# A change to a kernel

A Trainium2 kernel in raw Bass. Each change is traced through the code before it is run; then its result is given, and at the end why.

## The inputs

From the reference program:

~~~python
kernel_name = 'mk_gnn_preln_d2_gnn_r8_118a41'
~~~

The reference program's inputs, by name, type and shape:

~~~text
x: float32 [12500, 128]
src: int32 [200000]
dst: int32 [200000]
edge_attr_50: float32 [200000, 50]
L0_gnn_W_rel: float32 [128, 128]
L0_gnn_W_root: float32 [128, 128]
L0_gnn_b_rel: float32 [128]
L1_gnn_We1: float32 [50, 128]
L1_gnn_be1: float32 [128]
L1_gnn_We2: float32 [128, 128]
L1_gnn_be2: float32 [128]
L1_gnn_Wn1: float32 [128, 128]
L1_gnn_bn1: float32 [128]
L1_gnn_Wn2: float32 [128, 128]
L1_gnn_bn2: float32 [128]
~~~

## The kernel

This version passes the check below.

~~~python
from contextlib import ExitStack
import concourse.bass as bass
from concourse import mybir
F32 = mybir.dt.float32
I32 = mybir.dt.int32
ALU = mybir.AluOpType
ACT = mybir.ActivationFunctionType
AX = mybir.AxisListType
P = 128
N_NODES = 12500
N_EDGES = 200000
D = 128
D_EDGE = 50
EPS = 1e-5
TB = 4
BLOCK = TB * P
N_BLOCKS = -(-N_EDGES // BLOCK)
U = 17
ITERS = N_BLOCKS // U
assert ITERS * U == N_BLOCKS
GROUPS = -(-N_NODES // BLOCK)
N_PAD = GROUPS * BLOCK
BLOCKS_PAD = 512
BASE_MAX = N_PAD - P
HALF = 9
EF_BLOCKS = 3
EF_GROUPS = -(-U // EF_BLOCKS)
assert EF_GROUPS % 2 == 0
LATE = GROUPS - (ITERS - 1)
LATE_STEPS = -(-GROUPS // LATE)
assert LATE > 0 and BASE_MAX > N_NODES and LATE * LATE_STEPS - GROUPS < LATE
def build(nc, x, src_cols, dst_cols, dst_blocks, ef_blocks, w_rel_t, w_root_t, b_rel, we1, be1, we2, be2,
          wn1, bn1, wn2, bn2, out):
    h1_rows = nc.dram_tensor("h1_rows", (N_PAD, D), F32, kind="Internal").ap()
    y_rows = nc.dram_tensor("y_rows", (N_PAD, D), F32, kind="Internal").ap()
    lo_dram = nc.dram_tensor("lo_dram", (P, BLOCKS_PAD // P), I32, kind="Internal").ap()
    hi_dram = nc.dram_tensor("hi_dram", (P, BLOCKS_PAD // P), I32, kind="Internal").ap()
    def node_group(rows, g):
        return rows.rearrange("(g t p) f -> g p t f", t=TB, p=P)[bass.ds(g, 1)].rearrange("g p t f -> p (g t) f")
    with ExitStack() as ctx:
        def sb(name, shape, dt=F32):
            return ctx.enter_context(nc.sbuf_tensor(name, shape, dt))
        def bank(name):
            return ctx.enter_context(nc.psum_tensor(name, [P, TB * P], F32))
        def sem(name):
            return ctx.enter_context(nc.semaphore(name))
        agg = [sb("agg0", [P, N_PAD]), sb("agg1", [P, N_PAD])]
        rows = sb("rows", [P, U, TB, D])
        onehot = sb("onehot", [P, 2, TB, P])
        idx = sb("idx", [P, U * TB], I32)
        dst_sb = sb("dst_sb", [P, N_BLOCKS, TB], I32)
        dst_rel = sb("dst_rel", [P, N_BLOCKS, TB])
        blk_sb = agg[1][:, 0:BLOCKS_PAD // P * BLOCK].bitcast(I32).rearrange("p (c e) -> p c e", e=BLOCK)
        lo_sb = sb("lo_sb", [P, BLOCKS_PAD // P], I32)
        hi_sb = sb("hi_sb", [P, BLOCKS_PAD // P], I32)
        base_all = sb("base_all", [P, BLOCKS_PAD], I32)
        hi_row = sb("hi_row", [1, BLOCKS_PAD], I32)
        base_row = sb("base_row", [1, BLOCKS_PAD], I32)
        diff_row = sb("diff_row", [1, BLOCKS_PAD], I32)
        due_row = sb("due_row", [1, N_BLOCKS], I32)
        span = sb("span", [1, 2], I32)
        plan = sb("plan", [1, 2], I32)
        iota_i = sb("iota_i", [P, P], I32)
        part_i = sb("part_i", [P, 1], I32)
        iota_f = sb("iota_f", [P, P])
        part_f = sb("part_f", [P, 1])
        ident = sb("ident", [P, P])
        eps = sb("eps", [P, 1])
        w_rel_sb, w_root_sb = sb("w_rel_sb", [D, D]), sb("w_root_sb", [D, D])
        we1_sb, we2_sb = sb("we1_sb", [D_EDGE, D]), sb("we2_sb", [D, D])
        wn1_sb, wn2_sb = sb("wn1_sb", [D, D]), sb("wn2_sb", [D, D])
        be1_col, bn1_col = sb("be1_col", [D, 1]), sb("bn1_col", [D, 1])
        b_rel_all, be2_all, bn2_all = sb("b_rel_all", [P, D]), sb("be2_all", [P, D]), sb("bn2_all", [P, D])
        e_stats, e_mv = sb("e_stats", [P, U, TB, 6]), sb("e_mv", [P, U, TB, 2])
        e_std, e_rstd, e_shift = sb("e_std", [P, U, TB]), sb("e_rstd", [P, U, TB]), sb("e_shift", [P, U, TB])
        n_stats, n_mv = sb("n_stats", [P, LATE, TB, 6]), sb("n_mv", [P, LATE, TB, 2])
        n_std, n_rstd = sb("n_std", [P, LATE, TB]), sb("n_rstd", [P, LATE, TB])
        n_shift = sb("n_shift", [P, LATE, TB])
        xs, ys = sb("xs", [P, LATE, TB, D]), sb("ys", [P, LATE, TB, D])
        def node_sets(name, k):
            return [sb(name, [P, TB, D])[:, :, :]] + [rows[:, (LATE - 1) * k + r, :, :] for r in range(LATE - 1)]
        def flat(sets):
            return [s.rearrange("p t f -> p (t f)") for s in sets]
        hs, h1s = node_sets("hs", 0), node_sets("h1s", 1)
        hT, aggT = flat(node_sets("hT", 2)), flat(node_sets("aggT", 3))
        ef = [sb("ef_a", [D_EDGE, EF_BLOCKS, BLOCK]), sb("ef_b", [D_EDGE, EF_BLOCKS, BLOCK])]
        hidden = sb("hidden", [P, 2, BLOCK])
        iota_ps = bank("iota_ps")
        seg = [bank("seg_a"), bank("seg_b")]
        hid_ps, ew_ps = bank("hid_ps"), bank("ew_ps")
        node_t, node_o = [bank("node_t"), hid_ps, ew_ps], [bank("node_o"), *seg]
        assert LATE <= 3
        s_idx_a, s_idx_b = sem("s_idx_a"), sem("s_idx_b")
        s_dst, s_blk, s_lo_out, s_hi_out = sem("s_dst"), sem("s_blk"), sem("s_lo_out"), sem("s_hi_out")
        s_lohi, s_lohi_back = sem("s_lohi"), sem("s_lohi_back")
        s_wts = sem("s_wts")
        s_iota, s_const, s_setup, s_plan = sem("s_iota"), sem("s_const"), sem("s_setup"), sem("s_plan")
        s_ident, s_pass = sem("s_ident"), sem("s_pass")
        s_rows = [[sem(f"s_rows{l}_{u}") for u in range(U)] for l in range(2)]
        s_seg = [sem("s_seg_done0"), sem("s_seg_done1")]
        s_acc = [sem("s_acc_done0"), sem("s_acc_done1")]
        s_onehot = [sem("s_onehot0"), sem("s_onehot1")]
        s_bn, s_recip, s_add = sem("s_bn"), sem("s_recip"), sem("s_add")
        s_stats, s_std, s_shift, s_h = sem("s_stats"), sem("s_std"), sem("s_shift"), sem("s_h")
        s_ef = [sem("s_ef_a"), sem("s_ef_b")]
        s_hid, s_silu, s_ew, s_msg = sem("s_hid_done"), sem("s_silu"), sem("s_ew_done"), sem("s_msg")
        s_nx, s_nh, s_nhT, s_nT, s_nbias = sem("s_nx"), sem("s_nh"), sem("s_nhT"), sem("s_nT"), sem("s_nbias")
        s_nx1 = sem("s_nx1")
        s_nbn, s_nstats = [sem("s_nbn0"), sem("s_nbn1")], [sem("s_nstats0"), sem("s_nstats1")]
        s_nstd, s_nrecip = [sem("s_nstd0"), sem("s_nstd1")], [sem("s_nrecip0"), sem("s_nrecip1")]
        s_nshift = [sem("s_nshift0"), sem("s_nshift1")]
        s_no, s_nh1, s_ny, s_h1_out, s_y_out = sem("s_no"), sem("s_nh1"), sem("s_ny"), sem("s_h1_out"), sem("s_y_out")
        s_my, s_mhid, s_msilu, s_mo, s_mbias = sem("s_my"), sem("s_mhid"), sem("s_msilu"), sem("s_mo"), sem("s_mbias")
        s_mout, s_out = sem("s_mout"), sem("s_out")
        block = ctx.enter_context(nc.Block())
        N_WTS = 11
        def done(i, u):
            return i * U + (U + u + 1)
        def slot_free(i, u, slots):
            if u >= slots:
                return done(i, u - slots)
            return done(i, max(v for v in range(U) if v % slots == u % slots) - U)
        def hold(eng, s, value):
            eng.wait_ge(s, value)
            eng.nop(nofuse=True)
        def load_plan(eng):
            eng.wait_ge(s_plan, 1)
            passes = eng.value_load(plan[0:1, 0:1], min_val=1, max_val=-(-N_PAD // P) + 1)
            n_late = eng.value_load(plan[0:1, 1:2], min_val=1, max_val=LATE_STEPS)
            return passes, n_late
        def loop_group(it):
            return (it + (GROUPS - 1)) % GROUPS
        def late_groups(j):
            return [(j * LATE + (GROUPS - LATE + r)) % GROUPS for r in range(LATE)]
        def side_by_side(updates):
            for u in sorted(updates[0]):
                for steps in updates:
                    steps[u]()
        def updates(passes, n_late):
            return passes * ITERS + n_late * LATE
        @block.sync
        def _(sp):
            def load_idx(it, first, last, s):
                sp.dma_start(idx[:, first * TB:last * TB],
                             src_cols[:, bass.ds(it * (U * TB) + first * TB, (last - first) * TB)]).then_inc(s, 16)
            load_idx(0, 0, HALF, s_idx_a)
            load_idx(0, HALF, U, s_idx_b)
            sp.dma_start(blk_sb[:, :, :], dst_blocks.rearrange("p (c e) -> p c e", e=BLOCK)).then_inc(s_blk, 16)
            sp.dma_start(dst_sb[:, :, :], dst_cols.rearrange("p (k t) -> p k t", t=TB)).then_inc(s_dst, 16)
            sp.wait_ge(s_lohi, 2)
            sp.dma_start(lo_dram, lo_sb[:, :]).then_inc(s_lo_out, 16)
            sp.dma_start(hi_dram, hi_sb[:, :]).then_inc(s_hi_out, 16)
            lo_row = lo_dram.rearrange("p c -> (p c)").rearrange("(a k) -> a k", a=1)
            sp.wait_ge(s_lo_out, 16)
            sp.dma_start(base_row[:, :], lo_row).then_inc(s_lohi_back, 16)
            sp.dma_start(base_all[:, :], lo_row.to_broadcast([P, BLOCKS_PAD])).then_inc(s_lohi_back, 16)
            sp.wait_ge(s_hi_out, 16)
            sp.dma_start(hi_row[:, :], hi_dram.rearrange("p c -> (p c)").rearrange("(a k) -> a k", a=1)
                         ).then_inc(s_lohi_back, 16)
            for dst, w in ((w_rel_sb, w_rel_t), (w_root_sb, w_root_t), (we1_sb, we1), (we2_sb, we2),
                           (wn1_sb, wn1), (wn2_sb, wn2), (be1_col, be1), (bn1_col, bn1)):
                sp.dma_start(dst[:, :], w).then_inc(s_wts, 16)
            for dst, b in ((b_rel_all, b_rel), (be2_all, be2), (bn2_all, bn2)):
                sp.dma_start(dst[:, :], b.to_broadcast([P, D])).then_inc(s_wts, 16)
            passes, n_late = load_plan(sp)
            def node_x(groups, n):
                hold(sp, s_ny, n + 1)
                for r, g in enumerate(groups):
                    sp.dma_start(xs[:, r, :, :], node_group(x, g)).then_inc(s_nx, 16)
            with sp.Fori(0, passes) as p:
                with sp.Fori(0, ITERS) as it:
                    i = p * ITERS + it
                    node_x([loop_group(it)], i)
                    for u in range(HALF):
                        hold(sp, s_rows[0][u], i * (16 * TB) + 16 * TB)
                    load_idx(it + 1, 0, HALF, s_idx_a)
                    for u in range(HALF, U):
                        hold(sp, s_rows[0][u], i * (16 * TB) + 16 * TB)
                    load_idx(it + 1, HALF, U, s_idx_b)
            with sp.Fori(0, n_late) as j:
                node_x(late_groups(j), passes * ITERS + j * LATE)
            hold(sp, s_y_out, updates(passes, n_late) * 16)
            def node_y(groups, n):
                hold(sp, s_mout, n + 1)
                for r, g in enumerate(groups):
                    sp.dma_start(ys[:, r, :, :], node_group(y_rows, g)).then_inc(s_my, 16)
            with sp.Fori(0, passes) as p:
                with sp.Fori(0, ITERS) as it:
                    i = p * ITERS + it
                    for u in range(U):
                        g, blocks = u // EF_BLOCKS, min(EF_BLOCKS, U - u)
                        if u % EF_BLOCKS == 0:
                            hold(sp, s_hid, done(i, u - EF_BLOCKS - 1) if g else done(i, EF_BLOCKS * (EF_GROUPS - 1) - 1 - U))
                            sp.dma_start(ef[g % 2][:, 0:blocks, :],
                                         ef_blocks[bass.ds(it * U + u, blocks)].rearrange("k c e -> c k e")
                                         ).then_inc(s_ef[g % 2], 16)
                        if u == 3:
                            node_y([loop_group(it)], i)
                        if u == HALF + EF_BLOCKS:
                            for v in range(HALF):
                                hold(sp, s_rows[1][v], i * (16 * TB) + 16 * TB)
                            load_idx(it + 1, 0, HALF, s_idx_a)
                    for v in range(HALF, U):
                        hold(sp, s_rows[1][v], i * (16 * TB) + 16 * TB)
                    load_idx(it + 1, HALF, U, s_idx_b)
            with sp.Fori(0, n_late) as j:
                node_y(late_groups(j), passes * ITERS + j * LATE)
        @block.gpsimd
        def _(pool):
            nc.gpsimd.iota(iota_i[:, :], pattern=[[1, P]], base=0, channel_multiplier=0)
            nc.gpsimd.iota(part_i[:, :], pattern=[[0, 1]], base=0, channel_multiplier=1)
            nc.gpsimd.iota(due_row[:, :], pattern=[[BLOCK, ITERS], [0, U]], base=0,
                           channel_multiplier=0).then_inc(s_iota, 1)
            passes_so_far = pool.alloc_register("passes_so_far")
            pool.reg_mov(passes_so_far, 1)
            def gather(layer, table, i, loads_before):
                for u in range(U):
                    if u == 0:
                        hold(pool, s_idx_a, (loads_before + i) * 16 + 16)
                    if u == HALF:
                        hold(pool, s_idx_b, (loads_before + i) * 16 + 16)
                    hold(pool, s_seg[layer], slot_free(i, u, U))
                    for t in range(TB):
                        j = u * TB + t
                        pool.indirect_dma_start(
                            out=rows[:, u, t, :], out_offset=None, in_=table,
                            in_offset=bass.IndirectOffsetOnAxis(ap=idx[:, j:j + 1], axis=0),
                        ).then_inc(s_rows[layer][u], 16)
            with pool.Fori(0, passes_so_far) as p:
                with pool.Fori(0, ITERS) as it:
                    gather(0, x, p * ITERS + it, 0)
                hold(pool, s_plan, 1)
                pool.reg_load(passes_so_far, plan[0:1, 0:1])
            passes, n_late = load_plan(pool)
            hold(pool, s_h1_out, updates(passes, n_late) * 16)
            hold(pool, s_ny, updates(passes, n_late) + 1)
            with pool.Fori(0, passes) as p:
                with pool.Fori(0, ITERS) as it:
                    gather(1, h1_rows, p * ITERS + it, passes * ITERS)
        @block.tensor
        def _(pe):
            pe.sem_inc(s_seg[0], U)
            pe.sem_inc(s_seg[1], U)
            pe.sem_inc(s_hid, U)
            pe.sem_inc(s_ew, U)
            passes, n_late = load_plan(pe)
            pe.wait_ge(s_wts, 16 * N_WTS)
            pe.wait_ge(s_ident, 1)
            def segment_sum(layer, i, u):
                pe.wait_ge(s_acc[layer], slot_free(i, u, 2))
                for t in range(TB):
                    mm = pe.matmul(seg[u % 2][:, 0:P], rows[:, u, t, :], onehot[:, u % 2, t, :],
                                   start=(t == 0), stop=(t == TB - 1))
                mm.then_inc(s_seg[layer], 1)
            def node_update0(n, r):
                def transpose():
                    pe.wait_ge(s_nh, n + 1)
                    for t in range(TB):
                        tr = pe.transpose(node_t[r][:, t * P:(t + 1) * P], hs[r][:, t, :], ident[:, :])
                    tr.then_inc(s_nhT, 1)
                def product():
                    pe.wait_ge(s_nT, n + 1)
                    for t in range(TB):
                        o = node_o[r][:, t * D:(t + 1) * D]
                        pe.matmul(o, hT[r][:, t * P:(t + 1) * P], w_root_sb[:, :], start=True, stop=False)
                        mm = pe.matmul(o, aggT[r][:, t * P:(t + 1) * P], w_rel_sb[:, :], start=False, stop=True)
                    mm.then_inc(s_no, 1)
                return {7: transpose, 9: product}
            with pe.Fori(0, passes) as p:
                with pe.Fori(0, ITERS) as it:
                    i = p * ITERS + it
                    steps = node_update0(i, 0)
                    for u in range(U):
                        if u in steps:
                            steps[u]()
                        pe.wait_ge(s_onehot[0], i * U + u + 1)
                        pe.wait_ge(s_h, i * U + u + 1)
                        segment_sum(0, i, u)
            hold(pe, s_acc[0], done(passes * ITERS, -1))
            with pe.Fori(0, n_late) as j:
                side_by_side([node_update0(passes * ITERS + j * LATE + r, r) for r in range(LATE)])
            def edge_hidden(i, u):
                g, k = u // EF_BLOCKS, u % EF_BLOCKS
                if k == 0:
                    pe.wait_ge(s_ef[g % 2], i * (8 * EF_GROUPS) + 16 * (g // 2 + 1))
                pe.matmul(hid_ps[:, :], we1_sb[:, :], ef[g % 2][:, k, :], start=True, stop=True).then_inc(s_hid, 1)
            def edge_weights(i, u):
                pe.wait_ge(s_silu, i * U + u + 1)
                for t in range(TB):
                    mm = pe.matmul(ew_ps[:, t * D:(t + 1) * D], hidden[:, u % 2, t * P:(t + 1) * P], we2_sb[:, :],
                                   start=True, stop=True)
                mm.then_inc(s_ew, 1)
            HIDDEN_AT = 2
            def node_update1(g, n, r, acc_done):
                def hidden_layer():
                    hold(pe, s_acc[1], acc_done)
                    pe.matmul(node_t[r][:, :], wn1_sb[:, :], agg[1][:, bass.ds(g * BLOCK, BLOCK)],
                              start=True, stop=True).then_inc(s_mhid, 1)
                def product():
                    pe.wait_ge(s_msilu, n + 1)
                    for t in range(TB):
                        mm = pe.matmul(node_o[r][:, t * D:(t + 1) * D], hT[r][:, t * P:(t + 1) * P], wn2_sb[:, :],
                                       start=True, stop=True)
                    mm.then_inc(s_mo, 1)
                return {HIDDEN_AT: hidden_layer, 5: product}
            with pe.Fori(0, passes) as p:
                with pe.Fori(0, ITERS) as it:
                    i = p * ITERS + it
                    steps = node_update1(loop_group(it), i, 0, done(i, HIDDEN_AT - 1))
                    edge_hidden(i, 0)
                    for u in range(U):
                        edge_weights(i, u)
                        if u + 1 < U:
                            edge_hidden(i, u + 1)
                        if u in steps:
                            steps[u]()
                        pe.wait_ge(s_msg, i * U + u + 1)
                        segment_sum(1, i, u)
            with pe.Fori(0, n_late) as j:
                side_by_side([node_update1(g, passes * ITERS + j * LATE + r, r, done(passes * ITERS, -1))
                              for r, g in enumerate(late_groups(j))])
        @block.scalar
        def _(act):
            passes, n_late = load_plan(act)
            act.wait_ge(s_const, 1)
            act.wait_ge(s_wts, 16 * N_WTS)
            def edge_std(i, u):
                act.wait_ge(s_stats, i * U + u + 1)
                nc.scalar.activation(e_std[:, u, :], e_mv[:, u, :, 1], ACT.Sqrt, bias=eps[:, :]).then_inc(s_std, 1)
            def edge_relu(i, u):
                act.wait_ge(s_shift, i * U + u + 1)
                for t in range(TB):
                    op = nc.scalar.activation(rows[:, u, t, :], rows[:, u, t, :], ACT.Relu,
                                              bias=e_shift[:, u, t:t + 1], scale=e_rstd[:, u, t:t + 1])
                op.then_inc(s_h, 1)
            def node_std(n, r, ln):
                act.wait_ge(s_nstats[ln], n + 1)
                nc.scalar.activation(n_std[:, r, :], n_mv[:, r, :, 1], ACT.Sqrt, bias=eps[:, :]).then_inc(s_nstd[ln], 1)
            def node_relu(dst, n, r, ln):
                act.wait_ge(s_nshift[ln], n + 1)
                for t in range(TB):
                    op = nc.scalar.activation(dst[:, t, :], xs[:, r, t, :], ACT.Relu,
                                              bias=n_shift[:, r, t:t + 1], scale=n_rstd[:, r, t:t + 1])
                op.then_inc((s_nh, s_nh1)[ln], 1)
            TURN_AT = 8
            def node_update0(g, n, r, acc_done, issued):
                def turned():
                    act.wait_ge(s_nhT, n + 1)
                    nc.scalar.activation(hT[r], node_t[r][:, :], ACT.Copy)
                    act.wait_ge(s_acc[0], acc_done)
                    nc.scalar.activation(aggT[r], agg[0][:, bass.ds(g * BLOCK, BLOCK)],
                                         ACT.Copy).then_inc(s_nT, 1)
                def h1():
                    node_relu(h1s[r], n, r, 1)
                    act.wait_ge(s_nh1, n + 1)
                    act.dma_start(node_group(h1_rows, g), h1s[r]).then_inc(s_h1_out, 16)
                def y():
                    act.wait_ge(s_ny, n + 2)
                    act.dma_start(node_group(y_rows, g), ys[:, r, :, :]).then_inc(s_y_out, 16)
                def stored():
                    act.wait_ge(s_h1_out, issued * 16)
                    act.wait_ge(s_y_out, issued * 16)
                return {4: lambda: node_std(n, r, 0), 6: lambda: node_relu(hs[r], n, r, 0), TURN_AT: turned,
                        11: lambda: node_std(n, r, 1), 13: h1, 15: y, 16: stored}
            with act.Fori(0, passes) as p:
                with act.Fori(0, ITERS) as it:
                    i = p * ITERS + it
                    steps = node_update0(loop_group(it), i, 0, done(i, TURN_AT - 1), i + 1)
                    edge_std(i, 0)
                    for u in range(U):
                        if u in steps:
                            steps[u]()
                        edge_relu(i, u)
                        if u + 1 < U:
                            edge_std(i, u + 1)
            hold(act, s_seg[0], done(passes * ITERS, -1))
            with act.Fori(0, n_late) as j:
                n = passes * ITERS + j * LATE
                side_by_side([node_update0(g, n + r, r, done(passes * ITERS, -1), n + LATE)
                              for r, g in enumerate(late_groups(j))])
            def node_update1(g, n, r, issued):
                def hidden_layer():
                    act.wait_ge(s_mhid, n + 1)
                    nc.scalar.activation(hT[r], node_t[r][:, :], ACT.Silu, bias=bn1_col[:, :]).then_inc(s_msilu, 1)
                def result():
                    act.wait_ge(s_mout, n + 2)
                    act.dma_start(node_group(out, g), xs[:, r, :, :]).then_inc(s_out, 16)
                def stored():
                    act.wait_ge(s_out, issued * 16)
                return {3: hidden_layer, 9: result, 14: stored}
            with act.Fori(0, passes) as p:
                with act.Fori(0, ITERS) as it:
                    i = p * ITERS + it
                    steps = node_update1(loop_group(it), i, 0, i + 1)
                    for u in range(U):
                        act.wait_ge(s_hid, done(i, u))
                        act.wait_ge(s_ew, slot_free(i, u, 2))
                        nc.scalar.activation(hidden[:, u % 2, :], hid_ps[:, :], ACT.Silu,
                                             bias=be1_col[:, :]).then_inc(s_silu, 1)
                        if u in steps:
                            steps[u]()
            with act.Fori(0, n_late) as j:
                n = passes * ITERS + j * LATE
                side_by_side([node_update1(g, n + r, r, n + LATE) for r, g in enumerate(late_groups(j))])
        @block.vector
        def _(dve):
            v = nc.vector
            dve.sem_inc(s_acc[0], U)
            dve.sem_inc(s_acc[1], U)
            dve.sem_inc(s_ny, 1)
            dve.sem_inc(s_mout, 1)
            v.memset(eps[:, :], EPS).then_inc(s_const, 1)
            dve.wait_ge(s_iota, 1)
            v.tensor_copy(iota_ps[:, 0:P], iota_i[:, :])
            v.tensor_copy(iota_f[:, :], iota_i[:, :])
            v.tensor_copy(part_f[:, :], part_i[:, :]).then_inc(s_setup, 1)
            dve.wait_ge(s_setup, 1)
            v.tensor_scalar(ident[:, :], iota_f[:, :], part_f[:, 0:1], None, ALU.is_equal).then_inc(s_ident, 1)
            dve.wait_ge(s_blk, 16)
            v.tensor_reduce(lo_sb[:, :], blk_sb[:, :, :], AX.X, ALU.min).then_inc(s_lohi, 1)
            v.tensor_reduce(hi_sb[:, :], blk_sb[:, :, :], AX.X, ALU.max).then_inc(s_lohi, 1)
            v.memset(agg[0][:, :], 0.0)
            dve.wait_ge(s_lohi_back, 48)
            v.tensor_tensor(diff_row[:, :], hi_row[:, :], base_row[:, :], ALU.subtract).then_inc(s_setup, 1)
            dve.wait_ge(s_setup, 2)
            v.tensor_reduce(span[:, 0:1], diff_row[:, :], AX.X, ALU.max).then_inc(s_setup, 1)
            dve.wait_ge(s_setup, 3)
            v.tensor_tensor(diff_row[:, 0:N_BLOCKS], base_row[:, 0:N_BLOCKS], due_row[:, :],
                            ALU.subtract).then_inc(s_setup, 1)
            v.tensor_scalar(plan[:, 0:1], span[:, 0:1], 7, None, ALU.arith_shift_right).then_inc(s_setup, 1)
            dve.wait_ge(s_setup, 5)
            v.tensor_reduce(span[:, 1:2], diff_row[:, 0:N_BLOCKS], AX.X, ALU.min).then_inc(s_setup, 1)
            dve.wait_ge(s_setup, 6)
            v.tensor_scalar(plan[:, 0:1], plan[:, 0:1], 1.0, None, ALU.add).then_inc(s_setup, 1)
            v.tensor_scalar(span[:, 1:2], span[:, 1:2], 0.0, 1.0 - LATE_STEPS, ALU.is_ge, ALU.mult).then_inc(s_setup, 1)
            dve.wait_ge(s_setup, 8)
            v.tensor_scalar(plan[:, 1:2], span[:, 1:2], float(LATE_STEPS), None, ALU.add).then_inc(s_plan, 1)
            passes, n_late = load_plan(dve)
            dve.wait_ge(s_dst, 16)
            def window_targets():
                return v.tensor_tensor(dst_rel[:, :, :], dst_sb[:, :, :],
                                       base_all[:, 0:N_BLOCKS].unsqueeze(2).to_broadcast([P, N_BLOCKS, TB]),
                                       ALU.subtract)
            def next_pass(n):
                v.tensor_scalar(dst_rel[:, :, :], dst_rel[:, :, :], float(P), None, ALU.subtract)
                v.tensor_scalar(base_row[:, :], base_row[:, :], float(P), float(BASE_MAX), ALU.add,
                                ALU.min).then_inc(s_pass, 1)
                dve.wait_ge(s_pass, n)
            def one_hot(layer, i, it, u):
                dve.wait_ge(s_seg[layer], slot_free(i, u, 2))
                v.tensor_tensor(onehot[:, u % 2, :, :],
                                iota_ps[:, 0:P].unsqueeze(1).to_broadcast([P, TB, P]),
                                dst_rel[:, bass.ds(it * U + u, 1), :].rearrange("p k t -> p (k t)").unsqueeze(2)
                                .to_broadcast([P, TB, P]),
                                ALU.is_equal).then_inc(s_onehot[layer], 1)
            def add_window(layer, i, it, u):
                base = dve.value_load(base_row[0:1, bass.ds(it * U + u, 1)], min_val=0, max_val=BASE_MAX)
                window = agg[layer][:, bass.ds(base, P)]
                dve.wait_ge(s_seg[layer], done(i, u))
                dve.wait_ge(s_acc[layer], done(i, u - 1))
                v.tensor_tensor(window, seg[u % 2][:, 0:P], window, ALU.add).then_inc(s_acc[layer], 1)
            def edge_stats(i, u):
                dve.wait_ge(s_rows[0][u], i * (16 * TB) + 16 * TB)
                for t in range(TB):
                    op = v.bn_stats(e_stats[:, u, t, :], rows[:, u, t, :])
                op.then_inc(s_bn, 1)
                hold(dve, s_bn, i * U + u + 1)
                for t in range(TB):
                    op = v.bn_aggr(e_mv[:, u, t, :], e_stats[:, u, t, :])
                op.then_inc(s_stats, 1)
            def edge_shift(i, u):
                dve.wait_ge(s_std, i * U + u + 1)
                v.reciprocal(e_rstd[:, u, :], e_std[:, u, :]).then_inc(s_recip, 1)
                dve.wait_ge(s_recip, i * U + u + 1)
                v.scalar_tensor_tensor(e_shift[:, u, :], e_mv[:, u, :, 0], -1.0, e_rstd[:, u, :],
                                       ALU.mult, ALU.mult).then_inc(s_shift, 1)
            def node_stats(n, r, ln):
                for t in range(TB):
                    op = v.bn_stats(n_stats[:, r, t, :], xs[:, r, t, :])
                op.then_inc(s_nbn[ln], 1)
                hold(dve, s_nbn[ln], n + 1)
                for t in range(TB):
                    op = v.bn_aggr(n_mv[:, r, t, :], n_stats[:, r, t, :])
                op.then_inc(s_nstats[ln], 1)
            def node_shift(n, r, ln):
                dve.wait_ge(s_nstd[ln], n + 1)
                v.reciprocal(n_rstd[:, r, :], n_std[:, r, :]).then_inc(s_nrecip[ln], 1)
                dve.wait_ge(s_nrecip[ln], n + 1)
                v.scalar_tensor_tensor(n_shift[:, r, :], n_mv[:, r, :, 0], -1.0, n_rstd[:, r, :],
                                       ALU.mult, ALU.mult).then_inc(s_nshift[ln], 1)
            def node_update0(n, r, loaded):
                def stats_x():
                    dve.wait_ge(s_nx, loaded * 16)
                    node_stats(n, r, 0)
                def x1():
                    dve.wait_ge(s_no, n + 1)
                    o = node_o[r][:, :].rearrange("p (t f) -> p t f", t=TB)
                    v.tensor_tensor(o, o, b_rel_all[:, :].unsqueeze(1).to_broadcast([P, TB, D]),
                                    ALU.add).then_inc(s_nbias, 1)
                    dve.wait_ge(s_nbias, n + 1)
                    v.tensor_tensor(xs[:, r, :, :], o, xs[:, r, :, :], ALU.add).then_inc(s_nx1, 1)
                    dve.wait_ge(s_nx1, n + 1)
                    node_stats(n, r, 1)
                def y():
                    dve.wait_ge(s_nh1, n + 1)
                    v.tensor_tensor(ys[:, r, :, :], xs[:, r, :, :], h1s[r], ALU.add).then_inc(s_ny, 1)
                return {2: stats_x, 4: lambda: node_shift(n, r, 0), 9: x1, 11: lambda: node_shift(n, r, 1), 13: y}
            window_targets().then_inc(s_setup, 1)
            dve.wait_ge(s_setup, 9)
            with dve.Fori(0, passes) as p:
                with dve.Fori(0, ITERS) as it:
                    i = p * ITERS + it
                    steps = node_update0(i, 0, i + 1)
                    edge_stats(i, 0)
                    edge_stats(i, 1)
                    edge_shift(i, 0)
                    for u in range(U):
                        one_hot(0, i, it, u)
                        if u + 2 < U:
                            edge_stats(i, u + 2)
                        if u + 1 < U:
                            edge_shift(i, u + 1)
                        add_window(0, i, it, u)
                        if u in steps:
                            steps[u]()
                next_pass(p + 1)
            with dve.Fori(0, n_late) as j:
                n = passes * ITERS + j * LATE
                side_by_side([node_update0(n + r, r, n + LATE) for r in range(LATE)])
            v.memset(agg[1][:, :], 0.0)
            window_targets()
            v.tensor_copy(base_row[:, :], base_all[0:1, :]).then_inc(s_setup, 1)
            dve.wait_ge(s_setup, 10)
            def message(i, u):
                dve.wait_ge(s_ew, done(i, u))
                ew = ew_ps[:, :].rearrange("p (t f) -> p t f", t=TB)
                v.tensor_tensor(ew, ew, be2_all[:, :].unsqueeze(1).to_broadcast([P, TB, D]),
                                ALU.add).then_inc(s_add, 1)
                dve.wait_ge(s_add, i * U + u + 1)
                dve.wait_ge(s_rows[1][u], i * (16 * TB) + 16 * TB)
                v.tensor_tensor(rows[:, u, :, :], ew, rows[:, u, :, :], ALU.mult).then_inc(s_msg, 1)
            def node_update1(n, r, loaded):
                def result():
                    dve.wait_ge(s_mo, n + 1)
                    o = node_o[r][:, :].rearrange("p (t f) -> p t f", t=TB)
                    v.tensor_tensor(o, o, bn2_all[:, :].unsqueeze(1).to_broadcast([P, TB, D]),
                                    ALU.add).then_inc(s_mbias, 1)
                    dve.wait_ge(s_mbias, n + 1)
                    dve.wait_ge(s_my, loaded * 16)
                    v.tensor_tensor(xs[:, r, :, :], o, ys[:, r, :, :], ALU.add).then_inc(s_mout, 1)
                return {8: result}
            with dve.Fori(0, passes) as p:
                with dve.Fori(0, ITERS) as it:
                    i = p * ITERS + it
                    steps = node_update1(i, 0, i + 1)
                    for u in range(U):
                        one_hot(1, i, it, u)
                        message(i, u)
                        add_window(1, i, it, u)
                        if u in steps:
                            steps[u]()
                next_pass(passes + p + 1)
            with dve.Fori(0, n_late) as j:
                n = passes * ITERS + j * LATE
                side_by_side([node_update1(n + r, r, n + LATE) for r in range(LATE)])
def kernel(x, src, dst, edge_attr_50, L0_gnn_W_rel, L0_gnn_W_root, L0_gnn_b_rel, L1_gnn_We1, L1_gnn_be1,
           L1_gnn_We2, L1_gnn_be2, L1_gnn_Wn1, L1_gnn_bn1, L1_gnn_Wn2, L1_gnn_bn2):
    import numpy as np
    import concourse.bacc as bacc
    from concourse.bass_utils import run_bass_kernel_spmd as run
    edges_pad = N_BLOCKS * BLOCK
    x_pad = np.zeros((N_PAD, D), np.float32)
    x_pad[:N_NODES] = x
    src_pad = np.zeros(edges_pad, np.int32)
    src_pad[:N_EDGES] = src
    dst_pad = np.full(BLOCKS_PAD * BLOCK, N_NODES, np.int32)
    dst_pad[:N_EDGES] = dst
    ef_pad = np.zeros((edges_pad, D_EDGE), np.float32)
    ef_pad[:N_EDGES] = edge_attr_50
    src_cols = src_pad.reshape(-1, P).T
    arrays = {
        "x": x_pad,
        "src_cols": np.concatenate([src_cols, src_cols[:, :U * TB]], axis=1),
        "dst_cols": dst_pad[:edges_pad].reshape(-1, P).T,
        "dst_blocks": dst_pad.reshape(P, -1),
        "ef_blocks": ef_pad.reshape(N_BLOCKS, BLOCK, D_EDGE).transpose(0, 2, 1),
        "w_rel_t": np.asarray(L0_gnn_W_rel).T, "w_root_t": np.asarray(L0_gnn_W_root).T,
        "b_rel": np.asarray(L0_gnn_b_rel)[None, :],
        "we1": L1_gnn_We1, "be1": np.asarray(L1_gnn_be1)[:, None],
        "we2": L1_gnn_We2, "be2": np.asarray(L1_gnn_be2)[None, :],
        "wn1": L1_gnn_Wn1, "bn1": np.asarray(L1_gnn_bn1)[:, None],
        "wn2": L1_gnn_Wn2, "bn2": np.asarray(L1_gnn_bn2)[None, :],
    }
    arrays = {name: np.ascontiguousarray(a) for name, a in arrays.items()}
    nc = bacc.Bacc("TRN2", target_bir_lowering=False, num_devices=1)
    args = [nc.dram_tensor(name, a.shape, mybir.dt.from_np(a.dtype), kind="ExternalInput").ap()
            for name, a in arrays.items()]
    out = nc.dram_tensor("out", (N_PAD, D), F32, kind="ExternalOutput").ap()
    build(nc, *args, out)
    got = run(nc, [arrays], core_ids=[0])
    return got.results[0]["out"][:N_NODES]
~~~

## The check

Each version is built for the chip and then run in the instruction-level simulator with its race detector on. The run must end, and the outputs must be finite and agree with the reference within bounds. A version can fail by a data race, a semaphore race, a deadlock, NaN or inf, wrong values, a read of memory that it has not written, or a refusal by the build. The simulator fills memory that was never written with NaN and refuses most reads of bytes that still belong to an earlier tile. The race detector takes semaphore waits and drains, with what follows from them, as order. Queue order serves between TensorE's matmuls and transposes, except in the row-tile case below; on another engine it does not order a compute instruction's write after an earlier compute instruction's read, whatever the distance. It also counts as data races, when nothing orders them, two engines on one PSUM bank and 32-partition quadrant, reads included; two matmuls from different row tiles of one tiling mode into one bank and quadrant; and two Pool instructions in which different Q7 cores both read or both write the same 16 partitions, the cores being counted from each operand's start partition. A wait on an engine's compute instruction covers its earlier compute instructions. Most reads of SBUF or PSUM bytes last written under another tensor's name are refused, padding included.

## Change 1, to the kernel above

~~~diff
--- before.py
+++ after.py
@@ -24,6 +24,7 @@
 BASE_MAX = N_PAD - P
 HALF = 9
 EF_BLOCKS = 3
+HOT = 3
 EF_GROUPS = -(-U // EF_BLOCKS)
 assert EF_GROUPS % 2 == 0
 LATE = GROUPS - (ITERS - 1)
@@ -46,7 +47,7 @@
             return ctx.enter_context(nc.semaphore(name))
         agg = [sb("agg0", [P, N_PAD]), sb("agg1", [P, N_PAD])]
         rows = sb("rows", [P, U, TB, D])
-        onehot = sb("onehot", [P, 2, TB, P])
+        onehot = sb("onehot", [P, HOT, TB, P])
         idx = sb("idx", [P, U * TB], I32)
         dst_sb = sb("dst_sb", [P, N_BLOCKS, TB], I32)
         dst_rel = sb("dst_rel", [P, N_BLOCKS, TB])
@@ -87,8 +88,9 @@
         hidden = sb("hidden", [P, 2, BLOCK])
         iota_ps = bank("iota_ps")
         seg = [bank("seg_a"), bank("seg_b")]
-        hid_ps, ew_ps = bank("hid_ps"), bank("ew_ps")
-        node_t, node_o = [bank("node_t"), hid_ps, ew_ps], [bank("node_o"), *seg]
+        hid_ps, ew_ps = [bank("hid_a"), bank("hid_b")], [bank("ew_a"), bank("ew_b")]
+        node = bank("node")
+        node_t, node_o = [node, hid_ps[0], ew_ps[0]], [node, *seg]
         assert LATE <= 3
         s_idx_a, s_idx_b = sem("s_idx_a"), sem("s_idx_b")
         s_dst, s_blk, s_lo_out, s_hi_out = sem("s_dst"), sem("s_blk"), sem("s_lo_out"), sem("s_hi_out")
@@ -187,21 +189,12 @@
             with sp.Fori(0, passes) as p:
                 with sp.Fori(0, ITERS) as it:
                     i = p * ITERS + it
-                    for u in range(U):
-                        g, blocks = u // EF_BLOCKS, min(EF_BLOCKS, U - u)
-                        if u % EF_BLOCKS == 0:
-                            hold(sp, s_hid, done(i, u - EF_BLOCKS - 1) if g else done(i, EF_BLOCKS * (EF_GROUPS - 1) - 1 - U))
-                            sp.dma_start(ef[g % 2][:, 0:blocks, :],
-                                         ef_blocks[bass.ds(it * U + u, blocks)].rearrange("k c e -> c k e")
-                                         ).then_inc(s_ef[g % 2], 16)
-                        if u == 3:
-                            node_y([loop_group(it)], i)
-                        if u == HALF + EF_BLOCKS:
-                            for v in range(HALF):
-                                hold(sp, s_rows[1][v], i * (16 * TB) + 16 * TB)
-                            load_idx(it + 1, 0, HALF, s_idx_a)
-                    for v in range(HALF, U):
-                        hold(sp, s_rows[1][v], i * (16 * TB) + 16 * TB)
+                    node_y([loop_group(it)], i)
+                    for u in range(HALF):
+                        hold(sp, s_rows[1][u], i * (16 * TB) + 16 * TB)
+                    load_idx(it + 1, 0, HALF, s_idx_a)
+                    for u in range(HALF, U):
+                        hold(sp, s_rows[1][u], i * (16 * TB) + 16 * TB)
                     load_idx(it + 1, HALF, U, s_idx_b)
             with sp.Fori(0, n_late) as j:
                 node_y(late_groups(j), passes * ITERS + j * LATE)
@@ -241,15 +234,12 @@
         def _(pe):
             pe.sem_inc(s_seg[0], U)
             pe.sem_inc(s_seg[1], U)
-            pe.sem_inc(s_hid, U)
-            pe.sem_inc(s_ew, U)
             passes, n_late = load_plan(pe)
             pe.wait_ge(s_wts, 16 * N_WTS)
             pe.wait_ge(s_ident, 1)
-            def segment_sum(layer, i, u):
-                pe.wait_ge(s_acc[layer], slot_free(i, u, 2))
-                for t in range(TB):
-                    mm = pe.matmul(seg[u % 2][:, 0:P], rows[:, u, t, :], onehot[:, u % 2, t, :],
+            def segment_sum(layer, u):
+                for t in range(TB):
+                    mm = pe.matmul(seg[u % 2][:, 0:P], rows[:, u, t, :], onehot[:, u % HOT, t, :],
                                    start=(t == 0), stop=(t == TB - 1))
                 mm.then_inc(s_seg[layer], 1)
             def node_update0(n, r):
@@ -275,7 +265,8 @@
                             steps[u]()
                         pe.wait_ge(s_onehot[0], i * U + u + 1)
                         pe.wait_ge(s_h, i * U + u + 1)
-                        segment_sum(0, i, u)
+                        pe.wait_ge(s_acc[0], slot_free(i, u, 2))
+                        segment_sum(0, u)
             hold(pe, s_acc[0], done(passes * ITERS, -1))
             with pe.Fori(0, n_late) as j:
                 side_by_side([node_update0(passes * ITERS + j * LATE + r, r) for r in range(LATE)])
@@ -283,16 +274,18 @@
                 g, k = u // EF_BLOCKS, u % EF_BLOCKS
                 if k == 0:
                     pe.wait_ge(s_ef[g % 2], i * (8 * EF_GROUPS) + 16 * (g // 2 + 1))
-                pe.matmul(hid_ps[:, :], we1_sb[:, :], ef[g % 2][:, k, :], start=True, stop=True).then_inc(s_hid, 1)
+                pe.matmul(hid_ps[u % 2][:, :], we1_sb[:, :], ef[g % 2][:, k, :], start=True, stop=True
+                          ).then_inc(s_hid, 1)
             def edge_weights(i, u):
-                pe.wait_ge(s_silu, i * U + u + 1)
-                for t in range(TB):
-                    mm = pe.matmul(ew_ps[:, t * D:(t + 1) * D], hidden[:, u % 2, t * P:(t + 1) * P], we2_sb[:, :],
-                                   start=True, stop=True)
+                pe.wait_ge(s_silu, i * U + (u + 1))
+                for t in range(TB):
+                    mm = pe.matmul(ew_ps[u % 2][:, t * D:(t + 1) * D], hidden[:, u % 2, t * P:(t + 1) * P],
+                                   we2_sb[:, :], start=True, stop=True)
                 mm.then_inc(s_ew, 1)
             HIDDEN_AT = 2
             def node_update1(g, n, r, acc_done):
                 def hidden_layer():
+                    pe.wait_ge(s_mout, n + 1)
                     hold(pe, s_acc[1], acc_done)
                     pe.matmul(node_t[r][:, :], wn1_sb[:, :], agg[1][:, bass.ds(g * BLOCK, BLOCK)],
                               start=True, stop=True).then_inc(s_mhid, 1)
@@ -303,19 +296,28 @@
                                        start=True, stop=True)
                     mm.then_inc(s_mo, 1)
                 return {HIDDEN_AT: hidden_layer, 5: product}
+            edge_hidden(0, 0)
+            edge_hidden(0, 1)
+            edge_weights(0, 0)
             with pe.Fori(0, passes) as p:
                 with pe.Fori(0, ITERS) as it:
                     i = p * ITERS + it
                     steps = node_update1(loop_group(it), i, 0, done(i, HIDDEN_AT - 1))
-                    edge_hidden(i, 0)
                     for u in range(U):
-                        edge_weights(i, u)
-                        if u + 1 < U:
-                            edge_hidden(i, u + 1)
                         if u in steps:
                             steps[u]()
-                        pe.wait_ge(s_msg, i * U + u + 1)
-                        segment_sum(1, i, u)
+                        if u + 2 < U:
+                            edge_hidden(i, u + 2)
+                            edge_weights(i, u + 1)
+                        elif u + 1 < U:
+                            edge_weights(i, u + 1)
+                            edge_hidden(i + 1, u + 2 - U)
+                        else:
+                            edge_hidden(i + 1, u + 2 - U)
+                        pe.wait_ge(s_msg, i * U + (u + 1))
+                        segment_sum(1, u)
+                        if u + 1 == U:
+                            edge_weights(i + 1, 0)
             with pe.Fori(0, n_late) as j:
                 side_by_side([node_update1(g, passes * ITERS + j * LATE + r, r, done(passes * ITERS, -1))
                               for r, g in enumerate(late_groups(j))])
@@ -388,17 +390,31 @@
                 def stored():
                     act.wait_ge(s_out, issued * 16)
                 return {3: hidden_layer, 9: result, 14: stored}
+            def load_ef(it, g):
+                first, last = g * EF_BLOCKS, min((g + 1) * EF_BLOCKS, U)
+                act.dma_start(ef[g % 2][:, 0:last - first, :],
+                              ef_blocks[bass.ds(it * U + first, last - first)].rearrange("k c e -> c k e")
+                              ).then_inc(s_ef[g % 2], 16)
+            load_ef(0, 0)
+            load_ef(0, 1)
+            def edge_silu(i, u):
+                act.wait_ge(s_hid, i * U + (u + 1))
+                nc.scalar.activation(hidden[:, u % 2, :], hid_ps[u % 2][:, :], ACT.Silu,
+                                     bias=be1_col[:, :]).then_inc(s_silu, 1)
             with act.Fori(0, passes) as p:
                 with act.Fori(0, ITERS) as it:
                     i = p * ITERS + it
                     steps = node_update1(loop_group(it), i, 0, i + 1)
                     for u in range(U):
-                        act.wait_ge(s_hid, done(i, u))
-                        act.wait_ge(s_ew, slot_free(i, u, 2))
-                        nc.scalar.activation(hidden[:, u % 2, :], hid_ps[:, :], ACT.Silu,
-                                             bias=be1_col[:, :]).then_inc(s_silu, 1)
+                        edge_silu(i, u)
+                        g = u // EF_BLOCKS
+                        if u == min((g + 1) * EF_BLOCKS, U) - 1:
+                            load_ef(it + (g + 2) // EF_GROUPS, (g + 2) % EF_GROUPS)
                         if u in steps:
                             steps[u]()
+            edge_silu(passes * ITERS, 0)
+            edge_silu(passes * ITERS, 1)
+            hold(act, s_ew, passes * ITERS * U + 1)
             with act.Fori(0, n_late) as j:
                 n = passes * ITERS + j * LATE
                 side_by_side([node_update1(g, n + r, r, n + LATE) for r, g in enumerate(late_groups(j))])
@@ -446,9 +462,8 @@
                 v.tensor_scalar(base_row[:, :], base_row[:, :], float(P), float(BASE_MAX), ALU.add,
                                 ALU.min).then_inc(s_pass, 1)
                 dve.wait_ge(s_pass, n)
-            def one_hot(layer, i, it, u):
-                dve.wait_ge(s_seg[layer], slot_free(i, u, 2))
-                v.tensor_tensor(onehot[:, u % 2, :, :],
+            def one_hot(layer, it, u):
+                v.tensor_tensor(onehot[:, u % HOT, :, :],
                                 iota_ps[:, 0:P].unsqueeze(1).to_broadcast([P, TB, P]),
                                 dst_rel[:, bass.ds(it * U + u, 1), :].rearrange("p k t -> p (k t)").unsqueeze(2)
                                 .to_broadcast([P, TB, P]),
@@ -515,7 +530,8 @@
                     edge_stats(i, 1)
                     edge_shift(i, 0)
                     for u in range(U):
-                        one_hot(0, i, it, u)
+                        dve.wait_ge(s_seg[0], slot_free(i, u, HOT))
+                        one_hot(0, it, u)
                         if u + 2 < U:
                             edge_stats(i, u + 2)
                         if u + 1 < U:
@@ -531,13 +547,15 @@
             window_targets()
             v.tensor_copy(base_row[:, :], base_all[0:1, :]).then_inc(s_setup, 1)
             dve.wait_ge(s_setup, 10)
-            def message(i, u):
-                dve.wait_ge(s_ew, done(i, u))
-                ew = ew_ps[:, :].rearrange("p (t f) -> p t f", t=TB)
+            def edge_bias(i, u):
+                dve.wait_ge(s_ew, i * U + (u + 1))
+                ew = ew_ps[u % 2][:, :].rearrange("p (t f) -> p t f", t=TB)
                 v.tensor_tensor(ew, ew, be2_all[:, :].unsqueeze(1).to_broadcast([P, TB, D]),
                                 ALU.add).then_inc(s_add, 1)
-                dve.wait_ge(s_add, i * U + u + 1)
+            def message(i, u):
+                dve.wait_ge(s_add, i * U + (u + 1))
                 dve.wait_ge(s_rows[1][u], i * (16 * TB) + 16 * TB)
+                ew = ew_ps[u % 2][:, :].rearrange("p (t f) -> p t f", t=TB)
                 v.tensor_tensor(rows[:, u, :, :], ew, rows[:, u, :, :], ALU.mult).then_inc(s_msg, 1)
             def node_update1(n, r, loaded):
                 def result():
@@ -553,10 +571,18 @@
                 with dve.Fori(0, ITERS) as it:
                     i = p * ITERS + it
                     steps = node_update1(i, 0, i + 1)
+                    edge_bias(i, 0)
+                    one_hot(1, it, 0)
                     for u in range(U):
-                        one_hot(1, i, it, u)
                         message(i, u)
-                        add_window(1, i, it, u)
+                        if u + 1 < U:
+                            one_hot(1, it, u + 1)
+                        if u > 0:
+                            add_window(1, i, it, u - 1)
+                        if u + 1 < U:
+                            edge_bias(i, u + 1)
+                        else:
+                            add_window(1, i, it, u)
                         if u in steps:
                             steps[u]()
                 next_pass(passes + p + 1)
@@ -578,12 +604,13 @@
     ef_pad = np.zeros((edges_pad, D_EDGE), np.float32)
     ef_pad[:N_EDGES] = edge_attr_50
     src_cols = src_pad.reshape(-1, P).T
+    ef_cols = ef_pad.reshape(N_BLOCKS, BLOCK, D_EDGE).transpose(0, 2, 1)
     arrays = {
         "x": x_pad,
         "src_cols": np.concatenate([src_cols, src_cols[:, :U * TB]], axis=1),
         "dst_cols": dst_pad[:edges_pad].reshape(-1, P).T,
         "dst_blocks": dst_pad.reshape(P, -1),
-        "ef_blocks": ef_pad.reshape(N_BLOCKS, BLOCK, D_EDGE).transpose(0, 2, 1),
+        "ef_blocks": np.concatenate([ef_cols, ef_cols[:2 * EF_BLOCKS]]),
         "w_rel_t": np.asarray(L0_gnn_W_rel).T, "w_root_t": np.asarray(L0_gnn_W_root).T,
         "b_rel": np.asarray(L0_gnn_b_rel)[None, :],
         "we1": L1_gnn_We1, "be1": np.asarray(L1_gnn_be1)[:, None],
~~~

### Trace

1. The hunks in order.
 - `HOT = 3` is added, and `onehot` goes from 2 slots to 3 (2048 B more per partition).
 - PSUM: `hid_ps` and `ew_ps` become two banks each, and one bank `node` serves as both `node_t[0]` and `node_o[0]`.
 - SP: the ef loads and their `s_hid` holds are removed.
 - PE: the initial `U` increments of `s_hid` and `s_ew` go. `segment_sum` loses its `s_acc` wait, which layer 0 keeps at the call. Layer 1 is pipelined across iterations. `hidden_layer` gains `pe.wait_ge(s_mout, n + 1)`.
 - ACT: `load_ef` and `edge_silu` are added, the `s_ew` wait goes, and two trailing silus and a hold are added.
 - DVE: `one_hot` loses its wait in layer 1, `message` is split into `edge_bias` and `message`, and `add_window` is delayed one block.
 - Host: six ef blocks are appended.

2. Space. PSUM has iota_ps, seg_a, seg_b, hid_a, hid_b, ew_a, ew_b and node, which is eight banks out of eight.
 SBUF in bytes: agg 102400, rows 34816, onehot 6144, idx 272, dst_sb and dst_rel 12512, lo/hi 32, four 512-wide rows 8192, due_row 1564, span/plan 16.
 Iota, part, ident and eps take 1548, weights 3072, columns 8, biases 1536, e_* 2992, n_* 528, xs/ys 12288, node sets 8192, ef 12288, hidden 4096. The sum is 212496.
 The Trainium skill's SBUF page gives about 208 KiB usable, 212992. Rounding each tensor up to 32 B adds 368, giving 212864. It fits on these figures, with very little left.

3. ef loads. Do the moved loads overwrite blocks still being read? ACT loads group g+2 after `edge_silu` of group g's last block (u = 2, 5, 8, 11, 14, 16), whose wait on `s_hid` covers the last matmul reading that buffer. Each parity gets three loads per iteration, so 48 = 8·6 matches PE's `i * (8 * EF_GROUPS)`.
 On the last trip, it+1 = 23 reads blocks 391 to 396, and the array now has 397. The appended blocks equal blocks 0 to 5, as a second pass needs.

4. hid banks. U = 17 is odd, so blocks (i,16) and (i+1,0) share bank 0. At u = 15 PE issues `edge_weights(i, u + 1)`, waiting `s_silu` for block 16, before `edge_hidden(i + 1, 0)`. Bank 0 has been read by then. At a middle trip, u = 7, `edge_hidden(i, 9)` writes bank 1, whose block 7 was covered by `edge_weights(i, 7)` at u = 6. At u = 16, bank 1's block 15 was covered at u = 14.

5. hidden slots without the `s_ew` wait. Silu(u) waits `s_hid` for `edge_hidden(u)`, issued after `edge_weights(u-2)`. A wait on PE's instruction covers its earlier ones, so the slot's reader is finished. At the wrap, silu(i+1,0) follows `edge_weights(i,16)` in the same way.

6. ew banks. `edge_weights(u+1)` reuses the bank of u-1, whose `s_msg` PE awaited before `segment_sum(1, u-1)`. At the wrap, `edge_weights(i+1, 0)` comes after the wait on message 16, the previous owner of bank 0. No overlap remains.

7. onehot and seg in layer 1. `one_hot(u+1)` replaces the slot of u-2. `edge_bias(u)` has waited `s_ew` for `edge_weights(u)`, issued after `segment_sum(u-2)`, so the read is over. At the wrap, `edge_bias(i+1,0)` covers segment_sum 16.
 For seg, `segment_sum(u)` waits message u, and DVE executes `add_window(u-2)` before it. At u = 16 both windows 15 and 16 are added before the next message 0. Both close on `s_msg`.

8. Shared node bank in layer 0. Product waits `s_nT`, raised after ACT has read the transpose. The next transpose waits `s_nh`, which follows DVE's `node_shift`, itself after the previous `x1`. The late groups keep this for r = 0, and r = 1, 2 use separate output banks. Ordered.

9. Shared node bank in layer 1, main loop. DVE starts `s_mout` at 1, and each `result` adds 1. PE's `hidden_layer` for n = 0 waits 1. For n = 1 it waits 2, given by result 0 at DVE u = 8 of the previous trip. For n = 22 it waits 23, also met. Its `hold` on `done(i, 1)` needs `add_window(1)`, which DVE runs after message 2. That message needs `edge_weights(i, 2)`, issued at u = 1. The main loop advances.

10. Is the same `s_mout` wait met in the late loop? With one pass N = 23, and `n` is `passes * ITERS + j * LATE + r`, so 23, 24, 25 for r = 0, 1, 2. `side_by_side` runs key 2 for every r before key 5 for any. PE's order is therefore hidden r=0, hidden r=1, hidden r=2, product r=0, and so on.
 After the main loop `s_mout` is 1 + 23 = 24. Hidden r=0 waits 24 and goes. Hidden r=1 waits 25.

11. Who can raise `s_mout` to 25? Only DVE's late `result` for r=0, which first waits `s_mo` at 24. `s_mo` is 23 after the main loop, and its next increment is product r=0, key 5 on PE, queued behind the blocked hidden r=1. ACT's silu for r=0 raises `s_msilu` but cannot raise `s_mout`. PE waits for DVE, and DVE waits for a matmul PE has not reached. For any number of passes the values shift equally, and `n_late` is at least 1, so the cycle is always entered.

12. Remaining places. The trailing `edge_silu` calls match the two extra hidden products, and `hold(act, s_ew, passes * ITERS * U + 1)` matches the extra `edge_weights`. At the start of layer 1, hid_a and ew_a were transpose banks in layer 0's late loop, and the `s_nT` waits there cover ACT's reads.

13. Weighing. The pipelined accesses close on the waits traced above, and the space total is tight but fits as counted. The late loop's `s_mout` wait at r = 1 is unsatisfiable on every schedule. The forecast is a hang in layer 1's late node groups.

Verdict before the run: it deadlocks (chance of passing: 4 in 100).

### Result

The version was refused by the build.

~~~text
AssertionError: ran out of SBUF while allocating tensor hidden (dt.float32[128, 2, 512]); need 4096B, have 4064B (base=225280, top=229344)
  line 626, in kernel: build(nc, *args, out)
  line 88, in build: hidden = sb("hidden", [P, 2, BLOCK])
  line 43, in sb: return ctx.enter_context(nc.sbuf_tensor(name, shape, dt))
~~~

## Trying a fix

`hidden` needs 4096 B per partition and 4064 remain between base 225280 and top 229344, so the build stops 32 B short. The change set this off by growing `onehot` to `HOT` slots, 2048 B more; step 2 counted the space as sufficient. A repair has to free at least 32 B. `hi_row` is read only by the subtraction that fills `diff_row`, so that subtraction can run in place, and the later accesses to `diff_row` keep their `s_setup` waits. This frees 2048 B and keeps all three slots. Steps 10 and 11 already found a second fault behind it: the `s_mout` wait blocks r = 1. Only r = 0 shares `node`, so only r = 0 needs that wait.

~~~diff
--- before.py
+++ after.py
@@ -58,5 +58,5 @@
         hi_row = sb("hi_row", [1, BLOCKS_PAD], I32)
         base_row = sb("base_row", [1, BLOCKS_PAD], I32)
-        diff_row = sb("diff_row", [1, BLOCKS_PAD], I32)
+        diff_row = hi_row
         due_row = sb("due_row", [1, N_BLOCKS], I32)
         span = sb("span", [1, 2], I32)
@@ -286,5 +286,6 @@
             def node_update1(g, n, r, acc_done):
                 def hidden_layer():
-                    pe.wait_ge(s_mout, n + 1)
+                    if r == 0:
+                        pe.wait_ge(s_mout, n + 1)
                     hold(pe, s_acc[1], acc_done)
                     pe.matmul(node_t[r][:, :], wn1_sb[:, :], agg[1][:, bass.ds(g * BLOCK, BLOCK)],
~~~

The freed 2048 B exceed the missing 32 B and offset the growth of `onehot`. The in-place subtraction reads and writes the same elements, after the load of `hi_row` has been awaited. In the late loop r = 0 waits for `s_mout` at 24 plus 3 per trip, a count that earlier results have reached; r = 1 and 2 write other banks, whose readers the `s_acc`, `s_silu` and `s_msg` waits cover. A pipelining race that the build refusal hid remains the main risk. Chance of passing: 85 in 100.

The patched version failed with a semaphore race.

~~~text
SemaphoreRace: The program ends on core 0 but no engine of the core is ordered after these semaphore increments. Wait for each on core 0 before the program ends (a plain Pool drain also waits for Pool's own DMAs):
  semaphore $163 s_ef_b: Activation (I-2208) (incremented it to 1120)
~~~

### A second try, on top of the first

The build refusal is gone and the late loop ran through; another fault that the first one hid now shows. The message names `s_ef_b`, brought by ACT to 1120, with no engine ordered after that increment. Each iteration loads groups 1, 3 and 5 of that parity, 48 counts, and `load_ef(0, 1)` adds 16: with one pass, 23 · 48 + 16 = 1120. The last load is issued at u = 16 of the final trip, for group 1 of a trip that never comes. PE waits at most 1104, for group 5. The change set it off by moving the loads to ACT two groups ahead. `s_ef_a` ends at the same count, and the trailing `edge_hidden(i + 1, ...)` waits for it. A repair must wait for the full count; ACT, which issued the load, can do so after its loop.

~~~diff
--- before.py
+++ after.py
@@ -417,4 +417,5 @@
             edge_silu(passes * ITERS, 1)
             hold(act, s_ew, passes * ITERS * U + 1)
+            hold(act, s_ef[1], passes * ITERS * (8 * EF_GROUPS) + 16)
             with act.Fori(0, n_late) as j:
                 n = passes * ITERS + j * LATE
~~~

The hold asks for 23 · 48 + 16 = 1120 with one pass, exactly the final count, and for 48 per iteration more with further passes. Every load it counts is issued earlier by ACT itself, in program order, so it cannot deadlock. It takes no space and adds no access to memory. ACT is then ordered after the last `s_ef_b` increment. What remains is the chance of another fault behind this one, such as wrong values. Chance of passing: 90 in 100.

The patched version passed the check.

The run confirms that the patched version as a whole passes; it was not run on a chip. The patch cures the faults and keeps three `onehot` slots, but no run tested the `s_mout` guard alone. "A repair must wait for the full count" is too strong: leaving out the unused last load would also do. The hold orders ACT's late groups after that load, which they do not need; a hold after the late loop would serve too. The first try's sentence that the `s_acc`, `s_silu` and `s_msg` waits cover the readers of the banks of r = 1 and 2 holds only for the first late trip. From the second on, those readers are the silus and results of the trip before, and the `s_mout` wait of r = 0, which PE reaches first in each trip, covers them.

## Why change 1 failed

The allocator places a tensor only if its base plus its size stays at or below the top. With two `onehot` slots, the passing kernel left 2016 bytes after the last SBUF tensor.

The run showed a second rule: every DMA's semaphore increment needs an engine ordered after it when the program ends. Before the change SP loaded an ef group only for a trip that PE ran, so PE waited for each load. That order need not be a wait on the same semaphore: the last idx loads of layer 1 also serve no later trip, no wait counts their increments of `s_idx_a` and `s_idx_b`, and both the first kernel and the last patched version pass. Which order served there is not printed.

The trace in hindsight. Step 2 went wrong. Its sums, 212496 and 212864 rounded, recount correctly. It then closed with "It fits on these figures, with very little left", setting them against 212992, which is 224 KiB less exactly 16 KiB. The Trainium skill's SBUF page gives the usable size as about 208 KiB, so a margin of 128 bytes rested on an approximate figure. The `sb(...)` lines alone showed that the total lay within 0.3% of that figure and that `onehot` had added 2048 bytes; such a sum could not close the suspicion. Step 13 then repeated "tight but fits".

The message's base and top show where the margin went. Before `hidden` the rounded tensors take 208768 bytes, so the first starts at 16512, which is 128 past 16 KiB, and the top lies 32 below 224 KiB. What holds those bytes is not printed.

Step 3 missed the other fault that the runs showed. It checked that the last trip's loads stay inside the array and that the counts match PE's waits, but it did not ask who waits for the load that no later trip consumes.

Steps 10 and 11 named a deadlock: in the late loop, hidden r=1 waits on `s_mout` while product r=0 sits behind it on PE. By the code that cycle stands, but it was never run, since the refused build leaves no program. It was ranked first although the build comes earlier. The patched version does not have it, because only r = 0 waits.

To carry over. When a change grows a tensor in a nearly full SBUF, as the third `onehot` slot did here, a total within a few hundred bytes of the approximate usable size should not be closed as fitting, because the allocator's real base and top can differ from the round figure. When a change loads ahead across iterations and no later trip consumes the last load, either that load is left out or some engine must be ordered after its increment before the program ends; a wait for its full count gives that order.
